# ALiBi attention, quantized gated FFN, plain attention, two local-attention GEGLU layers

A Trainium2 kernel in Tile, and a series of changes to it. Each change is traced through the code, then its result is given.

The kernel keeps the activations of eight batches in `xn` and `xs` and runs `attention`, `ffn0`, `attention` again and `ffn1` over them. Both attentions are software pipelines of steps: TensorE forms the scores in PSUM, VectorE reduces their maxima, ScalarE takes the exponentials sixteen steps later, and `values` accumulates the weighted sums in `u["av"]`. `ffn1` is a second pipeline over 64 chunks, four to an item, in which `proj`, `scores`, `sums` and `geglu` work on chunks of different age in one trip of `t`. Matmuls and transposes of these two pipelines, the ScalarE work of `ffn1` and the DMAs issued through `held` are pinned to program order by `tc.keep_in_program_order`. Other instructions are ordered by recorded dependences between tiles and by the slots of each pool's tags.

## The inputs

The reference program's inputs, by name, type and shape:

~~~text
L0_attn_x: float32 [8, 512, 128]
L0_attn_W_qkv: float32 [384, 128]
L0_attn_b_qkv: float32 [384]
L0_attn_W_out: float32 [128, 128]
L0_attn_b_out: float32 [128]
L0_ffn_w_gate: float32 [352, 128]
L0_ffn_w_up: float32 [352, 128]
L0_ffn_w_down: float32 [128, 352]
L1_attn_W_qkv: float32 [384, 128]
L1_attn_b_qkv: float32 [384]
L1_attn_W_proj: float32 [128, 128]
L1_attn_b_proj: float32 [128]
L1_ffn_wqkv: float32 [2, 128, 1536]
L1_ffn_q_scale: float32 [2, 64]
L1_ffn_k_scale: float32 [2, 64]
L1_ffn_wo: float32 [2, 512, 128]
L1_ffn_ln_g: float32 [2, 128]
L1_ffn_ln_b: float32 [2, 128]
L1_ffn_w1: float32 [2, 128, 682]
L1_ffn_b1: float32 [2, 682]
L1_ffn_w2: float32 [2, 341, 128]
L1_ffn_b2: float32 [2, 128]
~~~

## The kernel

This version passes the check below.

~~~python
from contextlib import ExitStack
import numpy as np
import concourse.bass as bass
import concourse.tile as tile
from concourse import mybir
from concourse._compat import with_exitstack
F32 = mybir.dt.float32
F32R = mybir.dt.float32r
BF16 = mybir.dt.bfloat16
I32 = mybir.dt.int32
AF = mybir.ActivationFunctionType
ALU = mybir.AluOpType
AX = mybir.AxisListType
PSUM = bass.MemoryType.PSUM
P = 128
B, S, D = 8, 512, 128
NT = S // P
G = 4
LN_EPS = 1e-5
C_ID, C_TRI, C_SEL, C_MASK0, C_MASK, C_ROT = 0, 128, 256, 512, 640, 768
C_ALL = C_ROT + 4 * NT * 64
W_Q, W_K, W_V, W_O, W_ALL = 0, 128, 256, 384, 512
NI = 352
F_ALL = 2 * 3 * P + NI
I_CH = [(0, 128), (128, 128), (256, 96)]
HID = 341
H_CH = [(0, 128), (128, 128), (256, 85)]
HEADS, DH, INNER = 8, 64, 512
@with_exitstack
def body(ctx, tc, x, consts, rows, wa0, wa1, acols, bo, wf, wqkv, wo, w1, w2, cols, b2r, qs, ks, out):
    nc = tc.nc
    outer = ctx.enter_context(tc.tile_pool(name="outer", bufs=1))
    xn = outer.tile([P, B * NT, D], F32, name="xn")
    xs = outer.tile([P, B * NT, D], F32, name="xs")
    cst = outer.tile([P, C_ROT], F32, name="cst")
    acol = outer.tile([P, 2, 4], F32, name="acol")
    rowq = outer.tile([16, S], F32R, name="rowq")
    rowk = outer.tile([17, S], F32R, name="rowk")
    sel = outer.tile([P, 2 * P], BF16, name="sel")
    tri = outer.tile([P, P], BF16, name="tri")
    wa = [outer.tile([P, W_ALL], F32, name=f"wa{i}") for i in range(2)]
    wqkv_s = outer.tile([P, 2, 3 * INNER], F32, name="wqkv_s")
    wo_s = outer.tile([P, 2, 4, D], F32, name="wo_s")
    w1_s = outer.tile([P, 2, 2 * HID], F32, name="w1_s")
    w2_s = outer.tile([P, 2, 3, D], F32, name="w2_s")
    cols_s = outer.tile([P, 2, 8], F32, name="cols_s")
    stats = outer.tile([P, B * NT, 2], F32, name="stats")
    xv = x.rearrange("b (c p) d -> p b c d", p=P)
    nc.sync.dma_start(out=cst[:, 0:C_MASK0], in_=consts[:, 0:C_MASK0])
    nc.sync.dma_start(out=xn[:, 0:NT, :], in_=xv[:, 0])
    nc.scalar.dma_start(out=wa[0], in_=wa0)
    nc.scalar.dma_start(out=acol, in_=acols)
    half = outer.tile([P, NT], F32, name="half")
    nc.vector.memset(half, -0.5)
    ident = cst[:, C_ID : C_ID + P]
    nc.vector.tensor_copy(sel, cst[:, C_SEL : C_SEL + 2 * P])
    nc.vector.tensor_copy(tri, cst[:, C_TRI : C_TRI + P])
    with tc.tile_pool(name="rw", bufs=1) as once:
        raw = once.tile([17, 2, S], F32, name="raw")
        nc.scalar.dma_start(out=raw, in_=rows)
        nc.vector.tensor_copy(rowq, raw[0:16, 0, :])
        nc.vector.tensor_copy(rowk, raw[:, 1, :])
    held = lambda **k: tc.keep_in_program_order(nc.sync.dma_start(**k))
    def load_late():
        for b in range(1, B):
            held(out=xn[:, b * NT : (b + 1) * NT, :], in_=xv[:, b])
        held(out=cst[:, C_MASK0:C_ROT], in_=consts[:, C_MASK0:C_ROT])
        held(out=wa[1], in_=wa1)
        held(out=wqkv_s, in_=wqkv.rearrange("l p f -> p l f"))
        held(out=wo_s, in_=wo.rearrange("l (c p) d -> p l c d", p=P))
        held(out=w1_s, in_=w1.rearrange("l p f -> p l f"))
        held(out=w2_s, in_=w2.rearrange("l (c p) d -> p l c d", p=P))
        held(out=cols_s, in_=cols)
    def add_and_stats(pool, ps, base, b, c0, n):
        i0 = b * NT + c0
        nc.vector.tensor_tensor(xs[:, i0 : i0 + n, :], ps, base[:, i0 : i0 + n, :], ALU.add)
        bn = pool.tile([P, n, 6], F32, tag="bn", name="bn", bufs=2)
        for c in range(n):
            nc.vector.bn_stats(bn[:, c, :], xs[:, i0 + c, :])
        for c in range(n):
            nc.vector.bn_aggr(stats[:, i0 + c, :], bn[:, c, :])
    def layernorm(pool, b, on_act=False):
        r = pool.tile([P, NT], F32, tag="rstd", name="rstd", bufs=2)
        nc.gpsimd.tensor_scalar_add(r, stats[:, b * NT : (b + 1) * NT, 1], LN_EPS)
        nc.gpsimd.tensor_tensor(r, r, half, ALU.pow)
        if on_act:
            m = pool.tile([P, NT], F32, tag="mr", name="mr", bufs=2)
            nc.gpsimd.tensor_tensor(m, stats[:, b * NT : (b + 1) * NT, 0], r, ALU.mult)
            nc.gpsimd.tensor_scalar_mul(m, m, -1.0)
            for c in range(NT):
                i = b * NT + c
                nc.scalar.activation(xn[:, i, :], xs[:, i, :], AF.Identity, bias=m[:, c : c + 1], scale=r[:, c : c + 1])
            return
        for c in range(NT):
            i = b * NT + c
            nc.gpsimd.tensor_scalar(
                xn[:, i, :], xs[:, i, :], stats[:, i, 0:1], r[:, c : c + 1], ALU.subtract, ALU.mult
            )
    def attention(li, alibi, qs_, ks_, late=None):
        w, col = wa[li], acol[:, li]
        mm = lambda *a, **k: tc.keep_in_program_order(nc.tensor.matmul(*a, **k))
        tr = lambda *a, **k: tc.keep_in_program_order(nc.tensor.transpose(*a, **k))
        with ExitStack() as st:
            pool = lambda name, bufs, **k: st.enter_context(tc.tile_pool(name=f"{name}{li}", bufs=bufs, **k))
            const, work = pool("ac", 1), pool("aw", 2)
            dram = pool("ad", 2, space=bass.MemoryType.DRAM)
            p_s, p_t, p_av = pool("as", 2, space=PSUM), pool("at", 3, space=PSUM), pool("aav", 1, space=PSUM)
            bank = lambda name: p_t.tile([P, S], F32, tag="t", name=name)
            bvb = const.tile([P, P], F32, name="bvb")
            nc.vector.tensor_copy(bvb, col[:, 3:4].broadcast_to([P, P]))
            crow = const.tile([P, P], F32, name="crow")
            nc.scalar.dma_start(out=crow, in_=bo[li].partition_broadcast(P))
            qb = const.tile([P, 1], F32, name="qb")
            nc.vector.tensor_tensor(qb, col[:, 0:1], col[:, 1:2], ALU.mult)
            va = []
            for i in range(2):
                v = const.tile([P, NT, 16, 32], F32, name=f"va{i}")
                nc.gpsimd.memset(v, 0.0)
                nc.gpsimd.memset(v[:, :, :, 8:9], 1.0)
                va.append(v)
            def begin_x(b, h):
                ps = bank("xt_ps")
                for c in range(NT):
                    tr(ps[:, c * P : (c + 1) * P], xn[:, b * NT + c, :], ident)
                h["xT"] = work.tile([P, S], F32, tag="xT", name="xT", bufs=1)
                nc.scalar.copy(h["xT"], ps)
            def begin_qk(b, h, n):
                ps = bank("qk_ps")
                mm(ps, lhsT=w[:, n * P : (n + 1) * P], rhs=h["xT"], start=True, stop=True)
                t = work.tile([P, S], F32, tag=f"x{n}", name="x", bufs=1)
                if n == 0:
                    nc.scalar.activation(t, ps, AF.Identity, bias=qb, scale=col[:, 0:1])
                else:
                    nc.scalar.activation(t, ps, AF.Identity, bias=col[:, 2:3])
                parts = work.tile([P, 2, S], F32R, tag=f"hl{n}", name="parts", bufs=1)
                hi, lo = parts[:, 0, :], parts[:, 1, :]
                nc.gpsimd.tensor_copy(hi, t)
                nc.gpsimd.tensor_tensor(lo, t, hi.bitcast(F32), ALU.subtract)
                far = dram.tile([2, 2, 64, S], F32R, tag=f"far{n}", name="far")
                for j in range(2):
                    nc.sync.dma_start(
                        out=far[j].bitcast(F32).rearrange("a c t -> c a t"), in_=parts[64 * j : 64 * j + 64].bitcast(F32)
                    )
                h["far", n] = far
            def load_qk(b, h, n, part):
                dst, pp = (qs_, ks_)[n][b % 2], slice(4 * part, 4 * part + 4)
                for j in range(2):
                    both = h["far", n][j].bitcast(F32).rearrange("a (p d) t -> a d p t", d=8)
                    for r in range(4):
                        at = 64 * j + 8 * r
                        nc.sync.dma_start(
                            out=dst[at : at + 8, pp].bitcast(F32), in_=both[r // 2 if n == 0 else r % 2][:, pp]
                        )
            def begin_v(b, h):
                h["o"] = work.tile([P, NT, P], F32, tag="o", name="o", bufs=3)
                ps = bank("v_ps").rearrange("p (c d) -> p c d", c=NT)
                for c in range(NT):
                    mm(ps[:, c, :], lhsT=h["xT"][:, c * P : (c + 1) * P], rhs=w[:, W_V : W_V + P], start=True, stop=True)
                nc.scalar.copy(va[b % 2][:, :, :, 0:8], ps.rearrange("p c (h d) -> p c h d", d=8))
            def with_bias(b):
                for c in range(NT):
                    nc.gpsimd.tensor_tensor(xs[:, b * NT + c, :], xn[:, b * NT + c, :], crow, ALU.add)
            def corrected(ps, lo, at, stop):
                for a in range(2):
                    for j in range(2):
                        r = slice(64 * j, 64 * j + 64)
                        mm(
                            ps[j][:, lo + 64 * a : lo + 64 * a + 64], lhsT=sel[r, a * P : (a + 1) * P],
                            rhs=tri[r, at : at + 64], start=False, stop=stop and a == 1, skip_group_check=True,
                        )
            def step(u, i, v, k):
                if u:
                    blk, pp = i // 2, i % 2
                    p, lo = 2 * u["g"] + pp, (i // 2) * P
                    q, kk = qs_[u["b"] % 2], ks_[u["b"] % 2]
                    both = p_s.tile([P, 2, S], F32, tag="s", name="s_ps")
                    ps = [both[:, j, :] for j in range(2)]
                    for j in range(2):
                        r = slice(64 * j, 64 * j + 63)
                        mm(
                            ps[j], lhsT=q[r, p, lo : lo + P], rhs=kk[r, p, :], start=True, stop=not alibi,
                            skip_group_check=True,
                        )
                    if alibi:
                        corrected(ps, lo, 0, True)
                if v:
                    vp, vlo = 2 * v["g"] + k % 2, (k // 2) * P
                    q, kk = qs_[v["b"] % 2], ks_[v["b"] % 2]
                    ts = [bank("t_ps") for j in range(2)]
                    for j in range(2):
                        r = slice(64 * j, 64 * j + 64)
                        mm(
                            ts[j], lhsT=kk[r, vp, vlo : vlo + P], rhs=q[r, vp, :], start=True, stop=not alibi,
                            skip_group_check=True,
                        )
                if u:
                    if i == 0:
                        u["m"] = work.tile([P, 2, 2, NT], F32, tag="m", name="m")
                    nc.vector.tensor_reduce(u["m"][:, :, pp, blk], both, AX.X, ALU.max)
                if v:
                    if alibi:
                        corrected(ts, vlo, 64, True)
                    for j in range(2):
                        e = work.tile([P, S], F32, tag="e", name="e", bufs=13)
                        nc.scalar.activation(e, ts[j], AF.Exp, scale=float(SLOPES[2 * vp + j]) if alibi else 1.0)
                        v["e"].append(e)
            def shift(u):
                ps = bank("m_ps")[0:16, 0:P]
                tr(ps, u["m"].rearrange("p j a c -> p (j a c)"), ident)
                mt = work.tile([16, P], F32R, tag="mt", name="mt")
                nc.scalar.copy(mt, ps)
                q, g = qs_[u["b"] % 2], u["g"]
                for j in range(2):
                    at = 64 * j + 63
                    nc.gpsimd.dma_start(
                        out=q[at : at + 1, 2 * g : 2 * g + 2, :].bitcast(F32).rearrange("o a (c t) -> o (a c) t", t=P),
                        in_=mt[8 * j : 8 * j + 8, :].bitcast(F32),
                    )
            def values(u, blk):
                if blk == 0:
                    u["av"] = p_av.tile([P, S], F32, tag="av", name="av")
                for r in range(4):
                    mm(
                        u["av"][32 * r : 32 * r + 32, :], lhsT=va[u["b"] % 2][:, blk, 4 * u["g"] + r, :],
                        rhs=u["e"][4 * blk + r], start=(blk == 0), stop=(blk == NT - 1),
                    )
                if blk == NT - 1:
                    u["avs"] = work.tile([P, S], F32, tag="avs", name="avs")
                    nc.scalar.copy(u["avs"], u["av"])
            def divide(u):
                ps = bank("o_ps").rearrange("p (n r c) -> p n r c", n=NT, r=4)
                for c in range(NT):
                    tr(ps[:, c, :, :].rearrange("p r c -> p (r c)"), u["avs"][:, c * P : (c + 1) * P], ident)
                den = work.tile([P, NT, 4], F32, tag="den", name="den")
                nc.vector.reciprocal(den, ps[:, :, :, 8])
                g = u["g"]
                nc.vector.tensor_tensor(
                    u["h"]["o"][:, :, g * 32 : (g + 1) * 32].rearrange("p c (r d) -> p c r d", d=8),
                    ps[:, :, :, 0:8],
                    den.unsqueeze(3).broadcast_to([P, NT, 4, 8]),
                    ALU.mult,
                )
                u["e"] = u["av"] = u["avs"] = None
            def end_o(h):
                ps = bank("ot_ps")
                for c in range(NT):
                    tr(ps[:, c * P : (c + 1) * P], h["o"][:, c, :], ident)
                h["oT"] = work.tile([P, S], F32, tag="oT", name="oT", bufs=1)
                nc.scalar.copy(h["oT"], ps)
            def end_y(b, h):
                ps = bank("y_ps").rearrange("p (c d) -> p c d", c=NT)
                for c in range(NT):
                    mm(
                        ps[:, c, :], lhsT=h["oT"][:, c * P : (c + 1) * P], rhs=w[:, W_O : W_O + P], start=True, stop=True
                    )
                add_and_stats(work, ps, xs, b, 0, NT)
                layernorm(work, b)
            LAG, NU = 16, 2 * NT
            todo = {}
            later = lambda s, f, *a: todo.setdefault(s, []).append((f, a))
            batch, units = [{} for _ in range(B)], []
            for n in range(B * G):
                b, g = divmod(n, G)
                units.append({"b": b, "g": g, "h": batch[b], "e": []})
                s, z = n * NU, n * NU + LAG
                later(s + 9, shift, units[n])
                later(z + 12, divide, units[n])
                for blk in range(NT):
                    later(z + 2 * blk + 4, values, units[n], blk)
                if g == 0 and b + 1 < B:
                    early = max(s - 10, 1)
                    later(early, begin_x, b + 1, batch[b + 1])
                    later(early + 2, begin_qk, b + 1, batch[b + 1], 0)
                    later(early + 4, begin_qk, b + 1, batch[b + 1], 1)
                    for part in range(2):
                        for j in range(2):
                            later(s + 6 + 12 * part + 2 * j, load_qk, b + 1, batch[b + 1], j, part)
                    later(s + 20, begin_v, b + 1, batch[b + 1])
                    later(s + 20, with_bias, b + 1)
                if g == G - 1:
                    later(z + 15, end_o, batch[b])
                    later(z + 18, end_y, b, batch[b])
            begin_x(0, batch[0])
            begin_qk(0, batch[0], 0)
            begin_qk(0, batch[0], 1)
            for part in range(2):
                for j in range(2):
                    load_qk(0, batch[0], j, part)
            begin_v(0, batch[0])
            ps = bank("c_ps")[:, 0:P]
            mm(ps, lhsT=bvb, rhs=w[:, W_O : W_O + P], start=True, stop=True)
            nc.vector.tensor_tensor(crow, ps, crow, ALU.add)
            with_bias(0)
            if late:
                late()
            for s in range(B * G * NU + LAG + 20):
                n, i = divmod(s, NU)
                m, k = divmod(s - LAG, NU)
                step(units[n] if n < B * G else None, i, units[m] if 0 <= m < B * G else None, k)
                for f, a in todo.pop(s, []):
                    f(*a)
            assert not todo
    def ffn0():
        with ExitStack() as st:
            pool = lambda name, bufs, **k: st.enter_context(tc.tile_pool(name=f"f{name}", bufs=bufs, **k))
            const, work = pool("c", 1), pool("w", 2)
            p_g, p_t = pool("g", 2, space=PSUM), pool("t", 4, space=PSUM)
            def quantized(src, n, tag):
                nb = n // 16
                blocks = lambda t: t.rearrange("p (n k) -> p n k", k=16)
                over = lambda t: t.unsqueeze(2).broadcast_to([P, nb, 16])
                tile_ = lambda name, w: work.tile([P, w], F32, tag=f"{name}{tag}", name=name)
                sc, inv, y, m = tile_("sc", nb), tile_("inv", nb), tile_("y", n), tile_("m", n)
                nc.vector.tensor_reduce(sc, blocks(src), AX.X, ALU.max, apply_absolute_value=True)
                nc.vector.tensor_scalar(sc, sc, float(np.float32(1.0) / np.float32(6.0)), 1e-12, ALU.mult, ALU.max)
                nc.vector.reciprocal(inv, sc)
                nc.vector.tensor_scalar_mul(inv, inv, 1.0 - 2.0**-23)
                nc.gpsimd.tensor_tensor(blocks(y), blocks(src), over(inv), ALU.mult)
                nc.vector.tensor_single_scalar(m.bitcast(I32), y.bitcast(I32), 0x7F800000, ALU.bitwise_and)
                nc.vector.tensor_scalar(m, m, 1.0, 1.5 * 2.0**22, ALU.max, ALU.mult)
                nc.vector.tensor_tensor(y, y, m, ALU.add)
                nc.vector.tensor_tensor(y, y, m, ALU.subtract)
                nc.gpsimd.tensor_tensor(blocks(y), blocks(y), over(sc), ALU.mult)
                return y
            wgu = const.tile([P, 2, NI], F32, name="wgu")
            wd = const.tile([P, 3, D], F32, name="wd")
            wraw = const.tile([P, F_ALL], F32, name="wraw")
            nc.sync.dma_start(out=wraw, in_=wf)
            for j in range(2):
                wq = quantized(wraw[:, j * 3 * P : (j + 1) * 3 * P], 3 * P, "w")
                ps = p_t.tile([P, 3 * P], F32, tag="tr", name="w_ps")
                for c in range(3):
                    nc.tensor.transpose(ps[:, c * P : (c + 1) * P], wq[:, c * P : (c + 1) * P], ident)
                nc.scalar.copy(wgu[:, j, :], ps[:, 0:NI])
            wq = quantized(wraw[:, 6 * P : F_ALL], NI, "w")
            ps = p_t.tile([P, 3, P], F32, tag="tr", name="wd_ps")
            for c, (at, n) in enumerate(I_CH):
                nc.tensor.transpose(ps[0:n, c, :], wq[:, at : at + n], ident)
            for c, (at, n) in enumerate(I_CH):
                nc.scalar.copy(wd[0:n, c, :], ps[0:n, c, :])
            def begin(b):
                return quantized(xn[:, b * NT : (b + 1) * NT, :].rearrange("p c d -> p (c d)"), S, "x")
            def gated(b, xq):
                ps = p_t.tile([P, S], F32, tag="tr", name="xq_ps")
                for c in range(NT):
                    nc.tensor.transpose(ps[:, c * P : (c + 1) * P], xq[:, c * P : (c + 1) * P], ident)
                xqT = work.tile([P, S], F32, tag="xqT", name="xqT")
                nc.scalar.copy(xqT, ps)
                hq = []
                for half in range(2):
                    h = work.tile([P, 2, NI], F32, tag="h", name="h")
                    for t in range(2):
                        c = 2 * half + t
                        gp = p_g.tile([P, NI], F32, tag="g", name="gp")
                        up = p_g.tile([P, NI], F32, tag="u", name="up")
                        for j, ps in enumerate((gp, up)):
                            nc.tensor.matmul(
                                ps, lhsT=xqT[:, c * P : (c + 1) * P], rhs=wgu[:, j, :], start=True, stop=True
                            )
                        si = work.tile([P, NI], F32, tag="si", name="si")
                        nc.scalar.activation(si, gp, AF.Silu)
                        nc.vector.tensor_tensor(h[:, t, :], up, si, ALU.mult)
                    hq.append(quantized(h.rearrange("p t i -> p (t i)"), 2 * NI, "h"))
                return hq
            def down(b, hq):
                for half in range(2):
                    hT = work.tile([P, 3, 2, P], F32, tag="hT", name="hT")
                    for c, (at, n) in enumerate(I_CH):
                        ps = p_t.tile([P, 2, P], F32, tag="tr", name="hq_ps")
                        for t in range(2):
                            nc.tensor.transpose(ps[0:n, t, :], hq[half][:, t * NI + at : t * NI + at + n], ident)
                        nc.scalar.copy(hT[0:n, c], ps[0:n])
                    yp = p_t.tile([P, 2, D], F32, tag="tr", name="yp")
                    for t in range(2):
                        for c, (at, n) in enumerate(I_CH):
                            nc.tensor.matmul(
                                yp[:, t, :], lhsT=hT[0:n, c, t, :], rhs=wd[0:n, c, :], start=(c == 0), stop=(c == 2)
                            )
                    add_and_stats(work, yp, xn, b, 2 * half, 2)
                layernorm(work, b, on_act=True)
            xq = begin(0)
            before = None
            for b in range(B):
                hq = gated(b, xq)
                if b + 1 < B:
                    xq = begin(b + 1)
                if before:
                    down(*before)
                before = (b, hq)
            down(*before)
    def ffn1():
        mm = lambda *a, **k: tc.keep_in_program_order(nc.tensor.matmul(*a, **k))
        tr = lambda *a, **k: tc.keep_in_program_order(nc.tensor.transpose(*a, **k))
        act = lambda *a, **k: tc.keep_in_program_order(nc.scalar.activation(*a, **k))
        copy = lambda *a: tc.keep_in_program_order(nc.scalar.copy(*a))
        with ExitStack() as st:
            pool = lambda name, bufs, **k: st.enter_context(tc.tile_pool(name=f"l{name}", bufs=bufs, **k))
            const = pool("c", 1)
            p_qk, p_s, p_b = pool("q", 1, space=PSUM), pool("s", 1, space=PSUM), pool("b", 4, space=PSUM)
            bank = lambda name: p_b.tile([P, S], F32, tag="b", name=name)
            tiles = lambda t: t.rearrange("p (c d) -> p c d", c=NT)
            heads = lambda t: t.rearrange("p (h d) -> p h d", h=HEADS)
            PAD, K = 64, 2 * B
            tab = const.tile([P, 2, 2, 2, NT, DH], F32, name="tab")
            identb = const.tile([P, P], BF16, name="identb")
            nc.vector.tensor_copy(identb, ident)
            mask = const.tile([P, 2, 4, P], BF16, name="mask")
            for i, at in enumerate((C_MASK0, C_MASK)):
                nc.vector.tensor_copy(mask[:, i], cst[:, at : at + P].unsqueeze(1).broadcast_to([P, 4, P]))
            b2 = const.tile([P, 2, D], F32, name="b2")
            for l in range(2):
                nc.sync.dma_start(out=b2[:, l, :], in_=b2r[l].partition_broadcast(P))
            kTs = []
            for i in range(2):
                t = const.tile([P, 4, PAD + S], F32, name=f"kT{i}")
                nc.gpsimd.memset(t[:, :, 0:PAD], 0.0)
                kTs.append(t)
            with tc.tile_pool(name="lr", bufs=1) as once:
                rot = once.tile([P, 4, NT, DH], F32, name="rot")
                nc.sync.dma_start(out=rot.rearrange("p a c d -> p (a c d)"), in_=consts[:, C_ROT:C_ALL])
                sc = once.tile([P, 2, 2, DH], F32, name="sc")
                for l in range(2):
                    nc.sync.dma_start(out=sc[:, l, 0, :], in_=qs[l].partition_broadcast(P))
                    nc.sync.dma_start(out=sc[:, l, 1, :], in_=ks[l].partition_broadcast(P))
                for l in range(2):
                    for n in range(2):
                        s = lambda a, z: sc[:, l, n, a:z].unsqueeze(1).broadcast_to([P, NT, z - a])
                        for k, a, z, by in ((0, 0, 64, (0, 64)), (1, 0, 32, (32, 64)), (1, 32, 64, (0, 32))):
                            nc.gpsimd.tensor_tensor(
                                tab[:, l, n, k, :, a:z], rot[:, 2 * n + k, :, a:z], s(*by), ALU.mult
                            )
            ps = bank("b1_ps")
            for l in range(2):
                for j in range(2):
                    for c, (at, n) in enumerate(H_CH):
                        i = 6 * l + 3 * j + c
                        w = w1_s[:, l, j * HID + at : j * HID + at + n]
                        mm(ps[0:n, i : i + 1], lhsT=w, rhs=cols_s[:, l, 7:8], start=True, stop=True)
                        nc.vector.tensor_tensor(
                            cols_s[0:n, l, 3 * j + c : 3 * j + c + 1], ps[0:n, i : i + 1],
                            cols_s[0:n, l, 3 * j + c : 3 * j + c + 1], ALU.add,
                        )
            for l in range(2):
                nc.gpsimd.tensor_scalar_mul(w1_s[:, l, :], w1_s[:, l, :], cols_s[:, l, 6:7])
            work = pool("w", 2)
            item = [{} for _ in range(K)]
            chunk = [{} for _ in range(NT * K)]
            def shifted(src, name):
                h = work.tile([P, NT, D], F32, tag=name, name=name, bufs=1)
                nc.gpsimd.memset(h[0:1, 0, 64:128], 0.0)
                for at, n in ((0, 112), (112, 15)):
                    nc.sync.dma_start(out=h[at + 1 : at + 1 + n, :, 64:128], in_=src[at : at + n, :, 64:128])
                nc.sync.dma_start(out=h[0:1, 1:NT, 64:128], in_=src[P - 1 : P, 0 : NT - 1, 64:128])
                nc.sync.dma_start(out=h[:, :, 0:64], in_=src[:, :, 0:64])
                return h
            def transposed(src, name, bufs):
                ps = bank(name)
                for c in range(NT):
                    tr(ps[:, c * P : (c + 1) * P], src[:, c, :], ident)
                t = work.tile([P, S], F32, tag=name, name=name, bufs=bufs)
                copy(t, ps)
                return t
            def rows_of(k):
                return slice((k % B) * NT, (k % B + 1) * NT)
            def proj(k, c, h):
                l = k // B
                if c == 0:
                    item[k]["ss"] = work.tile([P, NT, 2 * HEADS], F32, tag="ss", name="ss")
                ps = p_qk.tile([P, 2, INNER], F32, tag="qk", name="qk_ps")
                for n in range(2):
                    mm(
                        ps[:, n, :], lhsT=item[k]["hT"][:, c * P : (c + 1) * P],
                        rhs=wqkv_s[:, l, n * INNER : (n + 1) * INNER], start=True, stop=True,
                    )
                sq = work.tile([P, 2 * INNER], F32, tag="sq", name="sq", bufs=1)
                act(sq, ps.rearrange("p n f -> p (n f)"), AF.Square)
                r = work.tile([P, 2, INNER], F32, tag="r", name="r", bufs=6)
                t2 = work.tile([P, 2, INNER], F32, tag="t2", name="t2")
                for n in range(2):
                    cos, sin = (tab[:, l, n, i, c, :] for i in range(2))
                    nc.vector.tensor_tensor(
                        heads(r[:, n]), heads(ps[:, n]), cos.unsqueeze(1).broadcast_to([P, HEADS, DH]), ALU.mult
                    )
                    for a in (0, 32):
                        nc.vector.tensor_tensor(
                            heads(t2[:, n])[:, :, a : a + 32], heads(ps[:, n])[:, :, 32 - a : 64 - a],
                            sin[:, a : a + 32].unsqueeze(1).broadcast_to([P, HEADS, 32]), ALU.mult,
                        )
                nc.vector.tensor_reduce(
                    item[k]["ss"][:, c, :], sq.rearrange("p (h d) -> p h d", d=DH), AX.X, ALU.add
                )
                nc.gpsimd.tensor_tensor(r, r, t2, ALU.add)
                h["r"] = r
                if c == NT - 1:
                    inverse_root(k)
            def inverse_root(k):
                ss = item[k]["ss"].rearrange("p c h -> p (c h)")
                y, t = (work.tile([P, NT * 2 * HEADS], F32, tag=n, name=n) for n in ("nrm", "nt"))
                nc.vector.tensor_scalar_max(ss, ss, 1e-24)
                nc.vector.tensor_single_scalar(y.bitcast(I32), ss.bitcast(I32), 1, ALU.logical_shift_right)
                nc.vector.tensor_single_scalar(y.bitcast(I32), y.bitcast(I32), 0x7FFFFFFF, ALU.bitwise_xor)
                nc.vector.tensor_scalar_mul(y, y, 1.8352575e-20)
                for i in range(3):
                    nc.vector.scalar_tensor_tensor(t, ss, -0.5, y, ALU.mult, ALU.mult)
                    nc.vector.tensor_tensor(t, t, y, ALU.mult)
                    nc.vector.scalar_tensor_tensor(y, t, 1.5, y, ALU.add, ALU.mult)
                item[k]["nrm"] = y.rearrange("p (c n h) -> p c n h", c=NT, n=2)
            def k_norm(k, c, h):
                r = h["r"]
                nc.gpsimd.tensor_tensor(
                    heads(r[:, 1]), heads(r[:, 1]), item[k]["nrm"][:, c, 1, :].unsqueeze(2).broadcast_to([P, HEADS, DH]),
                    ALU.mult,
                )
            def operands(k, c, h):
                r = h.pop("r")
                h["qT"] = work.tile([P, 4, P], F32, tag="qT", name="qT")
                for n, dst in ((0, h["qT"]), (1, kTs[k % 2][:, :, PAD + c * P : PAD + (c + 1) * P])):
                    ps = tiles(bank("t_ps"))
                    for i in range(4):
                        tr(ps[:, i, :], r[:, n, i * P : (i + 1) * P], ident)
                    copy(dst, ps)
            def scores(k, c, h):
                kT, qT = kTs[k % 2], h.pop("qT")
                sp = [p_s.tile([P, 4, P], F32, tag=f"s{s}", name="sp") for s in range(2)]
                for s in range(2):
                    mm(sp[s], lhsT=identb, rhs=mask[:, min(c, 1)], start=True, stop=False, skip_group_check=True)
                for pr in range(4):
                    for s in range(2):
                        r = slice(64 * s, 64 * s + 64)
                        for w in range(2):
                            at = c * P + 64 * w
                            mm(
                                sp[s][64 * w : 64 * w + 64, pr, :], lhsT=qT[r, pr, 64 * w : 64 * w + 64],
                                rhs=kT[r, pr, at : at + P], start=False, stop=pr == 3 and w == 1, skip_group_check=True,
                            )
                m = work.tile([P, 2, 4], F32, tag="m", name="m")
                for s in range(2):
                    nc.vector.tensor_reduce(m[:, s, :], sp[s], AX.X, ALU.max)
                nq = item[k]["nrm"][:, c, 0, :].rearrange("p (r s) -> p s r", s=2)
                nc.vector.scalar_tensor_tensor(m, m, -1.0, nq, ALU.mult, ALU.mult)
                v_of(k, c, h)
                pw = work.tile([P, 2, 4, P], F32, tag="pw", name="pw", bufs=3)
                den = work.tile([P, 2, 4], F32, tag="den", name="den")
                for s in range(2):
                    for pr in range(4):
                        act(
                            pw[:, s, pr, :], sp[s][:, pr, :], AF.Exp, bias=m[:, s, pr : pr + 1],
                            scale=nq[:, s, pr : pr + 1], accum_out=den[:, s, pr : pr + 1],
                        )
                nc.vector.reciprocal(den, den)
                nc.gpsimd.tensor_tensor(
                    pw.rearrange("p s r k -> p (s r) k"), pw.rearrange("p s r k -> p (s r) k"),
                    den.rearrange("p s r -> p (s r)").unsqueeze(2).broadcast_to([P, HEADS, P]), ALU.mult,
                )
                h["pw"] = pw
            def v_of(k, c, h):
                ps = bank("v_ps")
                mm(
                    ps, lhsT=item[k]["hT"][:, c * P : (c + 1) * P],
                    rhs=wqkv_s[:, k // B, 2 * INNER : 3 * INNER], start=True, stop=True,
                )
                v = work.tile([P, INNER], F32, tag="v", name="v", bufs=4)
                even = work.tile([P, INNER], F32, tag="ve", name="ve", bufs=4)
                copy(v, ps)
                if c == 0:
                    nc.gpsimd.memset(even[0:64], 0.0)
                else:
                    nc.sync.dma_start(out=even[0:64], in_=item[k]["v"][64:128])
                nc.sync.dma_start(out=even[64:128], in_=v[0:64])
                item[k]["v"] = v
                h["v"] = (even, v)
            def weights_T(k, c, h):
                pw = h.pop("pw")
                h["pT"] = work.tile([P, 2, 4, P], F32, tag="pT", name="pT")
                for s in range(2):
                    ps = tiles(bank("p_ps"))
                    for pr in range(4):
                        tr(ps[:, pr, :], pw[:, s, pr, :], ident)
                    nc.vector.tensor_copy(h["pT"][:, s], ps)
            def values(k, c, h):
                v, pT = h.pop("v"), h.pop("pT")
                ps = tiles(bank("o_ps"))
                for pr in range(4):
                    for w in range(2):
                        for s in range(2):
                            n = 2 * pr + s
                            mm(
                                ps[64 * s : 64 * s + 64, pr, 64 * w : 64 * w + 64],
                                lhsT=v[w][:, n * DH : (n + 1) * DH], rhs=pT[:, s, pr, 64 * w : 64 * w + 64],
                                start=True, stop=True,
                            )
                h["oT"] = work.tile([P, 4, P], F32, tag="oT", name="oT")
                nc.vector.tensor_copy(h["oT"], ps)
            def sums(j, z):
                ps, adds = bank("y_ps"), []
                if 0 <= j < LAST:
                    (k, c), oT = divmod(j, NT), chunk[j].pop("oT")
                    for i in range(4):
                        mm(ps[:, 0:D], lhsT=oT[:, i, :], rhs=wo_s[:, k // B, i, :], start=(i == 0), stop=(i == 3))
                    adds.append((ps[:, 0:D], (k % B) * NT + c, xs if k >= B else xn))
                if 0 <= z < LAST:
                    (k, c), u = divmod(z, NT), item[z // NT]["u"]
                    for i, (at, n) in enumerate(H_CH):
                        mm(
                            ps[:, D : 2 * D], lhsT=u[0:n, i, c * P : (c + 1) * P], rhs=w2_s[0:n, k // B, i, :],
                            start=(i == 0), stop=(i == 2),
                        )
                    adds.append((ps[:, D : 2 * D], (k % B) * NT + c, xs))
                for y, i, to in adds:
                    nc.vector.tensor_tensor(xs[:, i, :], y, to[:, i, :], ALU.add)
                if z >= B * NT and z % NT == NT - 1:
                    finished(z // NT - B)
            def normed(k):
                l, h = k // B, shifted(xs[:, rows_of(k), :], "hn")
                x = xs[:, rows_of(k), :]
                st_ = work.tile([P, NT, 2], F32, tag="st", name="st")
                bn = work.tile([P, NT, 6], F32, tag="bnh", name="bnh")
                for c in range(NT):
                    nc.vector.bn_stats(bn[:, c, :], h[:, c, :])
                for c in range(NT):
                    nc.vector.bn_aggr(st_[:, c, :], bn[:, c, :])
                r = work.tile([P, NT], F32, tag="rh", name="rh")
                nc.gpsimd.tensor_scalar_add(r, st_[:, :, 1], LN_EPS)
                nc.gpsimd.tensor_tensor(r, r, half, ALU.pow)
                for c in range(NT):
                    nc.gpsimd.tensor_scalar(
                        h[:, c, :], h[:, c, :], st_[:, c, 0:1], r[:, c : c + 1], ALU.subtract, ALU.mult
                    )
                nc.gpsimd.tensor_tensor(x, x, b2[:, l, :].unsqueeze(1).broadcast_to([P, NT, D]), ALU.add)
                if l:
                    nc.gpsimd.tensor_tensor(x, x, xn[:, rows_of(k), :], ALU.add)
                item[k]["hn"] = h
            def normed_T(k):
                item[k]["nT"] = transposed(item[k].pop("hn"), "nT", 1)
            def geglu(k):
                l, nT = k // B, item[k]["nT"]
                u = work.tile([P, 3, S], F32, tag="u", name="u", bufs=1)
                for c, (at, n) in enumerate(H_CH):
                    gp, ap = bank("gp"), bank("ap")
                    for ps, o in ((gp, HID), (ap, 0)):
                        mm(ps[0:n], lhsT=w1_s[:, l, o + at : o + at + n], rhs=nT, start=True, stop=True)
                    act(u[0:n, c, :], gp[0:n], AF.Gelu, bias=cols_s[0:n, l, 3 + c : 4 + c])
                    nc.vector.scalar_tensor_tensor(
                        u[0:n, c, :], ap[0:n], cols_s[0:n, l, c : c + 1], u[0:n, c, :], ALU.add, ALU.mult
                    )
                item[k]["u"] = u
            def finished(b):
                bn = work.tile([P, NT, 6], F32, tag="bnf", name="bnf")
                for c in range(NT):
                    nc.vector.bn_stats(bn[:, c, :], xs[:, b * NT + c, :])
                for c in range(NT):
                    nc.vector.bn_aggr(stats[:, b * NT + c, :], bn[:, c, :])
                layernorm(work, b)
                nc.sync.dma_start(out=ov[:, b], in_=xn[:, b * NT : (b + 1) * NT, :])
            ov = out.rearrange("b (c p) d -> p b c d", p=P)
            def load(k):
                item[k]["h"] = shifted((xs if k >= B else xn)[:, rows_of(k), :], "hq")
            def load_T(k):
                item[k]["hT"] = transposed(item[k].pop("h"), "hT", 3)
            LAST = NT * K
            def at_(j, f):
                if 0 <= j < LAST:
                    f(*divmod(j, NT), chunk[j])
            load(0)
            load_T(0)
            for t in range(LAST + 15):
                k, c = divmod(t, NT)
                if c == 1 and k + 1 < K:
                    load(k + 1)
                at_(t - 5, operands)
                at_(t - 4, k_norm)
                at_(t - 7, weights_T)
                at_(t, proj)
                if c == 1 and 0 <= k - 3 < K:
                    normed_T(k - 3)
                at_(t - 5, scores)
                sums(t - 8, t - 15)
                at_(t - 7, values)
                if c == 3:
                    if k + 1 < K:
                        load_T(k + 1)
                    if 0 <= k - 2 < K:
                        normed(k - 2)
                if c == 2 and 0 <= k - 3 < K:
                    geglu(k - 3)
    with tc.tile_pool(name="ops", bufs=1) as ops:
        qs_, ks_ = ([ops.tile([P, 8, S], F32R, name=f"{n}{i}") for i in range(2)] for n in "qk")
        for i in range(2):
            nc.vector.memset(qs_[i].bitcast(F32), 0.0)
            nc.gpsimd.memset(ks_[i].bitcast(F32), 0.0)
        def constant_rows(i, start):
            for j in range(2):
                for t, at, src in ((ks_[i], 63, rowk[16:17]), (qs_[i], 32, rowq), (ks_[i], 32, rowk[0:16])):
                    n = src.shape[0]
                    start(
                        out=t[64 * j + at : 64 * j + at + n].bitcast(F32),
                        in_=src.bitcast(F32).unsqueeze(1).broadcast_to([n, 8, S]),
                    )
        def first_late():
            constant_rows(1, held)
            load_late()
        constant_rows(0, nc.sync.dma_start)
        attention(0, True, qs_, ks_, first_late)
        for i in range(2):
            for j in range(2):
                nc.gpsimd.memset(ks_[i][64 * j + 32 : 64 * j + 48].bitcast(F32), 0.0)
        ffn0()
        attention(1, False, qs_, ks_)
    ffn1()
SLOPES = np.power(np.float32(2.0), np.float32(8.0) * np.arange(0, -16, -1, dtype=np.float32) / np.float32(16)).astype(
    np.float32
)
def _constants():
    p, f = np.arange(P)[:, None], np.arange(P)[None, :]
    c = np.zeros((P, C_ALL), np.float32)
    c[:, C_ID : C_ID + P] = p == f
    i = p % 64
    c[:, C_TRI : C_TRI + 64] = -2.0 * np.maximum(f[:, 0:64] - i, 0)
    c[:, C_TRI + 64 : C_TRI + P] = -2.0 * np.maximum(i - f[:, 0:64], 0)
    for a in range(2):
        c[:, C_SEL + a * P : C_SEL + (a + 1) * P] = f == 64 * a + i
    seen = (f >= i) & (f <= i + 64)
    c[:, C_MASK : C_MASK + P] = np.where(seen, 0.0, -1e30)
    c[:, C_MASK0 : C_MASK0 + P] = np.where(seen & ((p >= 64) | (f >= 64)), 0.0, -1e30)
    half = np.arange(0, DH, 2, dtype=np.float32)
    inv_freq = np.float32(1.0) / np.float32(10000.0) ** (half / np.float32(DH))
    t = np.arange(S, dtype=np.float32)
    freqs = (t[:, None] * inv_freq[None, :]).astype(np.float64)
    base = (half + np.float32(0.4 * DH)) / np.float32(1.4 * DH)
    power = (t - S // 2) / np.float32(32.0)
    scale = base.astype(np.float64)[None, :] ** power.astype(np.float64)[:, None]
    cos, sin = np.cos(freqs), np.sin(freqs)
    for n, sc in enumerate((8.0 * scale, 1.0 / scale)):
        for k, (a, z) in enumerate(((cos, cos), (-sin, sin))):
            tab = np.concatenate([a * sc, z * sc], 1).reshape(NT, P, DH).transpose(1, 0, 2)
            at = C_ROT + (2 * n + k) * NT * DH
            c[:, at : at + NT * DH] = tab.reshape(P, NT * DH)
    at, blk = np.arange(S) - S // 2, np.arange(S) // 64
    rows = np.zeros((17, 2, S), np.float32)
    for n in range(8):
        sign = np.where(blk <= n, 1.0, -1.0)
        rows[n, 0], rows[8 + n, 0] = blk == n, (blk == n) * at
        rows[n, 1], rows[8 + n, 1] = sign * at, -sign
    rows[16, 1] = -1.0
    return c, rows
def _attention_layout(w_qkv, b_qkv, w_out):
    order = np.arange(P).reshape(8, 2, 8).transpose(1, 0, 2).reshape(-1)
    w = np.zeros((P, W_ALL), np.float32)
    w[:, W_Q : W_Q + P] = w_qkv[0:P][order].T
    w[:, W_K : W_K + P] = w_qkv[P : 2 * P][order].T
    w[:, W_V : W_V + P] = w_qkv[2 * P :].T
    w[:, W_O : W_O + P] = w_out.T
    c = np.zeros((P, 4), np.float32)
    c[:, 1], c[:, 2], c[:, 3] = b_qkv[0:P][order], b_qkv[P : 2 * P][order], b_qkv[2 * P :]
    return w, c, order // 8
def kernel(**inputs):
    import concourse.bacc as _bacc
    from concourse.bass_utils import run_bass_kernel_spmd as _run
    a = {k: np.ascontiguousarray(v) for k, v in inputs.items()}
    consts, dist = _constants()
    wa, acols = [], []
    for l, out_w in ((0, "L0_attn_W_out"), (1, "L1_attn_W_proj")):
        w, c, head = _attention_layout(a[f"L{l}_attn_W_qkv"], a[f"L{l}_attn_b_qkv"], a[out_w])
        c[:, 0] = 8.0**-0.5 / (SLOPES[head] if l == 0 else 1.0)
        wa.append(w)
        acols.append(c)
    wf = np.zeros((P, F_ALL), np.float32)
    for n, name in enumerate(("L0_ffn_w_gate", "L0_ffn_w_up")):
        for c, (at, rows) in enumerate(I_CH):
            wf[0:rows, (3 * n + c) * P : (3 * n + c + 1) * P] = a[name][at : at + rows]
    wf[:, 6 * P :] = a["L0_ffn_w_down"]
    w2 = np.zeros((2, 3 * P, D), np.float32)
    w2[:, 0:HID] = a["L1_ffn_w2"]
    cols = np.zeros((P, 2, 8), np.float32)
    for half in range(2):
        for c, (at, n) in enumerate(H_CH):
            cols[0:n, :, 3 * half + c] = a["L1_ffn_b1"][:, half * HID + at : half * HID + at + n].T
    for n, name in enumerate(("L1_ffn_ln_g", "L1_ffn_ln_b")):
        cols[:, :, 6 + n] = a[name].T
    given = {
        "x": a["L0_attn_x"], "consts": consts, "rows": dist, "wa0": wa[0], "wa1": wa[1],
        "acols": np.stack(acols, 1), "bo": np.stack([a["L0_attn_b_out"], a["L1_attn_b_proj"]]),
        "wf": wf, "wqkv": a["L1_ffn_wqkv"], "wo": a["L1_ffn_wo"], "w1": a["L1_ffn_w1"], "w2": w2,
        "cols": cols, "b2r": a["L1_ffn_b2"], "qs": a["L1_ffn_q_scale"], "ks": a["L1_ffn_k_scale"],
    }
    given = {f"in_{k}": np.ascontiguousarray(v) for k, v in given.items()}
    nc = _bacc.Bacc("TRN2", target_bir_lowering=False, num_devices=1)
    args = [nc.dram_tensor(k, v.shape, mybir.dt.from_np(v.dtype), kind="ExternalInput").ap() for k, v in given.items()]
    args.append(nc.dram_tensor("out", (B, S, D), F32, kind="ExternalOutput").ap())
    with tile.TileContext(nc) as tc:
        body(tc, *args)
    r = _run(nc, [given], core_ids=[0])
    return r.results[0]["out"]
~~~

## The check

Each version is built for the chip and then run in the instruction-level simulator with its race detector on. The run must end, and the outputs must be finite and agree with the reference within bounds. A version can fail by a data race (a PSUM bank conflict among them), a semaphore race, a deadlock, NaN or inf, wrong values, a read of memory that it has not written, or a refusal by the build. The simulator fills memory that was never written with NaN and refuses most reads of bytes that still belong to an earlier tile. Tile gives a tile its slot at its first write; tiles of one tag take their slots in the order in which the code first writes them, while other ready work may be reordered; a deadlock over slots is found when the kernel is built.

## Change 1, to the kernel above

~~~diff
--- before.py
+++ after.py
@@ -216,15 +216,16 @@
                         out=q[at : at + 1, 2 * g : 2 * g + 2, :].bitcast(F32).rearrange("o a (c t) -> o (a c) t", t=P),
                         in_=mt[8 * j : 8 * j + 8, :].bitcast(F32),
                     )
-            def values(u, blk):
-                if blk == 0:
+            def values(u, blk, part):
+                if blk == 0 and part == 0:
                     u["av"] = p_av.tile([P, S], F32, tag="av", name="av")
+                at = slice(part * S // 2, (part + 1) * S // 2)
                 for r in range(4):
                     mm(
-                        u["av"][32 * r : 32 * r + 32, :], lhsT=va[u["b"] % 2][:, blk, 4 * u["g"] + r, :],
-                        rhs=u["e"][4 * blk + r], start=(blk == 0), stop=(blk == NT - 1),
-                    )
-                if blk == NT - 1:
+                        u["av"][32 * r : 32 * r + 32, at], lhsT=va[u["b"] % 2][:, blk, 4 * u["g"] + r, :],
+                        rhs=u["e"][4 * blk + r][:, at], start=(blk == 0), stop=(blk == NT - 1), skip_group_check=True,
+                    )
+                if blk == NT - 1 and part == 1:
                     u["avs"] = work.tile([P, S], F32, tag="avs", name="avs")
                     nc.scalar.copy(u["avs"], u["av"])
             def divide(u):
@@ -266,7 +267,8 @@
                 later(s + 9, shift, units[n])
                 later(z + 12, divide, units[n])
                 for blk in range(NT):
-                    later(z + 2 * blk + 4, values, units[n], blk)
+                    for part in range(2):
+                        later(z + 2 * blk + 3 + part, values, units[n], blk, part)
                 if g == 0 and b + 1 < B:
                     early = max(s - 10, 1)
                     later(early, begin_x, b + 1, batch[b + 1])
@@ -634,7 +636,7 @@
                 item[k]["nT"] = transposed(item[k].pop("hn"), "nT", 1)
             def geglu(k):
                 l, nT = k // B, item[k]["nT"]
-                u = work.tile([P, 3, S], F32, tag="u", name="u", bufs=1)
+                u = work.tile([P, 3, S], F32, tag="u", name="u", bufs=2)
                 for c, (at, n) in enumerate(H_CH):
                     gp, ap = bank("gp"), bank("ap")
                     for ps, o in ((gp, HID), (ap, 0)):
@@ -673,16 +675,15 @@
                 at_(t, proj)
                 if c == 1 and 0 <= k - 3 < K:
                     normed_T(k - 3)
+                if c == 2 and 0 <= k - 3 < K:
+                    geglu(k - 3)
+                if c == 3 and k + 1 < K:
+                    load_T(k + 1)
                 at_(t - 5, scores)
                 sums(t - 8, t - 15)
                 at_(t - 7, values)
-                if c == 3:
-                    if k + 1 < K:
-                        load_T(k + 1)
-                    if 0 <= k - 2 < K:
-                        normed(k - 2)
-                if c == 2 and 0 <= k - 3 < K:
-                    geglu(k - 3)
+                if c == 3 and 0 <= k - 2 < K:
+                    normed(k - 2)
     with tc.tile_pool(name="ops", bufs=1) as ops:
         qs_, ks_ = ([ops.tile([P, 8, S], F32R, name=f"{n}{i}") for i in range(2)] for n in "qk")
         for i in range(2):
~~~

It splits each attention `values` call into two column halves issued one step apart, each half starting its own accumulation at `blk == 0`, gives `u` two buffers, and moves `geglu` and `load_T` ahead of `scores` and `sums`. Two things are to be checked: whether each half of `u["av"]` sums all four blocks, and whether `geglu` can write its `u` while `sums` still needs the previous one.

`u["av"]` is `[P, S]` in F32: 2 KiB per partition, one PSUM bank, and each `r` writes one 32-partition quadrant of it. Block 0 runs part 0 at step `z + 3` and part 1 at `z + 4`, both with `start=(blk == 0)`. The Trainium skill (PSUM — Partial Sum Buffer) states that such a start clears the written-bits of the whole bank on the quadrants written. Part 1 thus clears the bits of columns 0 to 255, and block 1, part 0 at `z + 5` overwrites them. Keys 0 to 127 vanish from the sums of queries 0 to 255.

At `t = 4k + 2`, `geglu(k - 3)` takes the `u` slot of item `k - 5`, last read at `t = 4k - 2`. Item `k - 4`, which `sums` reads in that trip, keeps the other slot, so this place holds.

The lost block also feeds column 8, the denominator. `SLOPES[0]` is 1, so query 0 of head 0 keeps only keys with a distance penalty of 128 or more, under a maximum taken over all 512 keys. Such exponentials underflow, the sum is 0, and `nc.vector.reciprocal(den, ps[:, :, :, 8])` yields infinity.

Verdict: it produces NaN or inf.

Result: the version produced NaN or inf.

~~~text
NonfiniteError: den_781 has 264 nonfinite elements, 1.611328125%
~~~

## Change 2, to the kernel above

~~~diff
--- before.py
+++ after.py
@@ -104,7 +104,7 @@
             pool = lambda name, bufs, **k: st.enter_context(tc.tile_pool(name=f"{name}{li}", bufs=bufs, **k))
             const, work = pool("ac", 1), pool("aw", 2)
             dram = pool("ad", 2, space=bass.MemoryType.DRAM)
-            p_s, p_t, p_av = pool("as", 2, space=PSUM), pool("at", 3, space=PSUM), pool("aav", 1, space=PSUM)
+            p_s, p_t, p_av = pool("as", 3, space=PSUM), pool("at", 4, space=PSUM), pool("aav", 1, space=PSUM)
             bank = lambda name: p_t.tile([P, S], F32, tag="t", name=name)
             bvb = const.tile([P, P], F32, name="bvb")
             nc.vector.tensor_copy(bvb, col[:, 3:4].broadcast_to([P, P]))
@@ -123,7 +123,7 @@
                 for c in range(NT):
                     tr(ps[:, c * P : (c + 1) * P], xn[:, b * NT + c, :], ident)
                 h["xT"] = work.tile([P, S], F32, tag="xT", name="xT", bufs=1)
-                nc.scalar.copy(h["xT"], ps)
+                nc.vector.tensor_copy(h["xT"], ps)
             def begin_qk(b, h, n):
                 ps = bank("qk_ps")
                 mm(ps, lhsT=w[:, n * P : (n + 1) * P], rhs=h["xT"], start=True, stop=True)
@@ -181,8 +181,6 @@
                             ps[j], lhsT=q[r, p, lo : lo + P], rhs=kk[r, p, :], start=True, stop=not alibi,
                             skip_group_check=True,
                         )
-                    if alibi:
-                        corrected(ps, lo, 0, True)
                 if v:
                     vp, vlo = 2 * v["g"] + k % 2, (k // 2) * P
                     q, kk = qs_[v["b"] % 2], ks_[v["b"] % 2]
@@ -194,9 +192,12 @@
                             skip_group_check=True,
                         )
                 if u:
+                    if alibi:
+                        corrected(ps, lo, 0, True)
                     if i == 0:
                         u["m"] = work.tile([P, 2, 2, NT], F32, tag="m", name="m")
-                    nc.vector.tensor_reduce(u["m"][:, :, pp, blk], both, AX.X, ALU.max)
+                    for j in range(2):
+                        nc.vector.tensor_reduce(u["m"][:, j, pp, blk : blk + 1], ps[j], AX.X, ALU.max)
                 if v:
                     if alibi:
                         corrected(ts, vlo, 64, True)
~~~

It raises the `p_s` and `p_t` buffer counts to three and four, moves the `xT` copy to VectorE, issues the score corrections after the `ts` matmuls, and reduces each half of `both` separately. Two things are to be checked: whether the attention's PSUM pools fit in eight banks together, and whether each `tensor_reduce` reads its `ps[j]` after `corrected` has completed it.

`both` is `p_s.tile([P, 2, S], F32, tag="s", name="s_ps")`: 2 × 512 × 4 bytes are 4 KiB per partition, two banks of 2 KiB. `pool("as", 3, space=PSUM)` asks for three such slots, which is six banks. Every tile of `p_t` is the `[P, S]` F32 tile of `bank`, one bank, and `pool("at", 4, space=PSUM)` asks for four, 8 KiB. `av` needs one more. The old counts gave 4 + 3 + 1 = 8 banks; the new ones give 6 + 4 + 1 = 11. After `p_s` two banks remain, so the four of `at0` cannot be placed and `p_av` is never reached.

`corrected(ps, lo, 0, True)` now follows the `ts` matmuls but stands ahead of both reductions. Its matmuls go through `mm`, so TensorE runs them after the `start=True` matmuls on `ps`. `ts` lies in other banks, whose starts leave the written-bits of `ps[j]` alone. Each `tensor_reduce` reads the `ps[j]` that the corrections write, and that dependence orders it. This place is sound, but the build stops at the PSUM pools.

Verdict: the build refuses it.

Result: the version was refused by the build.

~~~text
ValueError: Not enough space for pool "at0" with 8 kb per partition, max_allocated=0 in MemoryType.PSUM. There was 2 banks left
  Pool allocated at kernel.py:104
  line 792, in kernel: body(tc, *args)
~~~

## Change 3, to the kernel above

~~~diff
--- before.py
+++ after.py
@@ -104,7 +104,7 @@
             pool = lambda name, bufs, **k: st.enter_context(tc.tile_pool(name=f"{name}{li}", bufs=bufs, **k))
             const, work = pool("ac", 1), pool("aw", 2)
             dram = pool("ad", 2, space=bass.MemoryType.DRAM)
-            p_s, p_t, p_av = pool("as", 2, space=PSUM), pool("at", 3, space=PSUM), pool("aav", 1, space=PSUM)
+            p_s, p_t, p_av = pool("as", 3, space=PSUM), pool("at", 4, space=PSUM), pool("aav", 1, space=PSUM)
             bank = lambda name: p_t.tile([P, S], F32, tag="t", name=name)
             bvb = const.tile([P, P], F32, name="bvb")
             nc.vector.tensor_copy(bvb, col[:, 3:4].broadcast_to([P, P]))
@@ -123,7 +123,7 @@
                 for c in range(NT):
                     tr(ps[:, c * P : (c + 1) * P], xn[:, b * NT + c, :], ident)
                 h["xT"] = work.tile([P, S], F32, tag="xT", name="xT", bufs=1)
-                nc.scalar.copy(h["xT"], ps)
+                nc.vector.tensor_copy(h["xT"], ps)
             def begin_qk(b, h, n):
                 ps = bank("qk_ps")
                 mm(ps, lhsT=w[:, n * P : (n + 1) * P], rhs=h["xT"], start=True, stop=True)
@@ -173,16 +173,13 @@
                     blk, pp = i // 2, i % 2
                     p, lo = 2 * u["g"] + pp, (i // 2) * P
                     q, kk = qs_[u["b"] % 2], ks_[u["b"] % 2]
-                    both = p_s.tile([P, 2, S], F32, tag="s", name="s_ps")
-                    ps = [both[:, j, :] for j in range(2)]
+                    ps = [p_s.tile([P, S], F32, tag="s", name="s_ps") for j in range(2)]
                     for j in range(2):
                         r = slice(64 * j, 64 * j + 63)
                         mm(
                             ps[j], lhsT=q[r, p, lo : lo + P], rhs=kk[r, p, :], start=True, stop=not alibi,
                             skip_group_check=True,
                         )
-                    if alibi:
-                        corrected(ps, lo, 0, True)
                 if v:
                     vp, vlo = 2 * v["g"] + k % 2, (k // 2) * P
                     q, kk = qs_[v["b"] % 2], ks_[v["b"] % 2]
@@ -194,9 +191,12 @@
                             skip_group_check=True,
                         )
                 if u:
+                    if alibi:
+                        corrected(ps, lo, 0, True)
                     if i == 0:
                         u["m"] = work.tile([P, 2, 2, NT], F32, tag="m", name="m")
-                    nc.vector.tensor_reduce(u["m"][:, :, pp, blk], both, AX.X, ALU.max)
+                    for j in range(2):
+                        nc.vector.tensor_reduce(u["m"][:, j, pp, blk : blk + 1], ps[j], AX.X, ALU.max)
                 if v:
                     if alibi:
                         corrected(ts, vlo, 64, True)
@@ -634,7 +634,7 @@
                 item[k]["nT"] = transposed(item[k].pop("hn"), "nT", 1)
             def geglu(k):
                 l, nT = k // B, item[k]["nT"]
-                u = work.tile([P, 3, S], F32, tag="u", name="u", bufs=1)
+                u = work.tile([P, 3, S], F32, tag="u", name="u", bufs=2)
                 for c, (at, n) in enumerate(H_CH):
                     gp, ap = bank("gp"), bank("ap")
                     for ps, o in ((gp, HID), (ap, 0)):
@@ -673,16 +673,15 @@
                 at_(t, proj)
                 if c == 1 and 0 <= k - 3 < K:
                     normed_T(k - 3)
+                if c == 2 and 0 <= k - 3 < K:
+                    geglu(k - 3)
+                if c == 3 and k + 1 < K:
+                    load_T(k + 1)
                 at_(t - 5, scores)
                 sums(t - 8, t - 15)
                 at_(t - 7, values)
-                if c == 3:
-                    if k + 1 < K:
-                        load_T(k + 1)
-                    if 0 <= k - 2 < K:
-                        normed(k - 2)
-                if c == 2 and 0 <= k - 3 < K:
-                    geglu(k - 3)
+                if c == 3 and 0 <= k - 2 < K:
+                    normed(k - 2)
     with tc.tile_pool(name="ops", bufs=1) as ops:
         qs_, ks_ = ([ops.tile([P, 8, S], F32R, name=f"{n}{i}") for i in range(2)] for n in "qk")
         for i in range(2):
~~~

It gives each score half its own `s` tile, deepens `p_s` and `p_t`, moves the `xT` copy to VectorE, delays the score corrections, double-buffers `u`, and moves `geglu` and `load_T` earlier. Two things are to be checked: whether three `s` slots serve two tiles a step without a circular wait, and whether `sums` still reads the right `u` after the newer `geglu` is issued.

Each `s` tile is now `[P, S]` F32, one bank, so the three pools take 3 + 4 + 1 = 8 banks. A step writes two `s` tiles; the next step's first takes the third slot and its second needs the slot of the earlier `ps[0]`. The `tensor_reduce` of that `ps[0]` frees it. It needs its own step's matmuls and `corrected`, all earlier in the pinned TensorE order, and a slot of `m`. Of the two `m` slots, unit n's is freed by `shift` at step `8n + 9`, ahead of unit n + 2 at `8n + 16`. The `ts` matmuls in between use `t` slots freed by ScalarE and VectorE reads of earlier TensorE work. No wait leads back to a later matmul.

At `t = 4k + 2`, `geglu(k - 3)` precedes `sums`, whose `z = 4(k - 4) + 3` is the last chunk of item `k - 4`. The read is `item[z // NT]["u"]`, chosen by item. The new tile takes the slot of item `k - 5`, last read at `t = 4k - 2`, so item `k - 4` keeps its own `u` until that read. `load_T(k + 1)` at `t = 4k + 3` takes the `hT` slot of item `k - 2`, last read by `v_of` at `t = 4k`.

Verdict: it passes the check.

Result: the version passed the check.

## Change 4, on top of change 3

~~~diff
--- before.py
+++ after.py
@@ -246,7 +246,7 @@
                 for c in range(NT):
                     tr(ps[:, c * P : (c + 1) * P], h["o"][:, c, :], ident)
                 h["oT"] = work.tile([P, S], F32, tag="oT", name="oT", bufs=1)
-                nc.scalar.copy(h["oT"], ps)
+                nc.vector.tensor_copy(h["oT"], ps)
             def end_y(b, h):
                 ps = bank("y_ps").rearrange("p (c d) -> p c d", c=NT)
                 for c in range(NT):
~~~

It moves the copy of the transposed attention output from PSUM into `h["oT"]` in `end_o` from ScalarE to VectorE. Two things are to be checked: whether `end_y`'s matmuls read `h["oT"]` only after the VectorE copy has written it, and whether the `ot_ps` bank of tag `t` is released without a circular wait against pinned TensorE work.

`end_o` of batch b runs at step `32b + 55`: four pinned transposes fill `ot_ps`, and `nc.vector.tensor_copy(h["oT"], ps)` moves it to SBUF. `end_y` runs at `32b + 58` and passes slices of `h["oT"]` as `lhsT`. The copy writes and the matmuls read one tile, so the recorded read-after-write dependence makes TensorE wait for VectorE. `oT` has one slot, and its next write is at `32b + 87`, 29 steps after those matmuls. The values stay F32, and VectorE may read PSUM.

The copy itself waits for the four transposes and for the `oT` slot, which `end_y` of the previous batch frees at step `32b + 26`. Tag `t` has four slots, and any `t` tile that takes the `ot_ps` slot after it has its TensorE work pinned behind these transposes. VectorE is not pinned in this loop, and its `tensor_reduce` and `divide` work also waits for no TensorE work that comes later in the pinned order. The copy can therefore run and release the bank, and no wait leads back to it.

Verdict: it passes the check.

Result: the version passed the check.

## Change 5, on top of change 4

~~~diff
--- before.py
+++ after.py
@@ -173,7 +173,8 @@
                     blk, pp = i // 2, i % 2
                     p, lo = 2 * u["g"] + pp, (i // 2) * P
                     q, kk = qs_[u["b"] % 2], ks_[u["b"] % 2]
-                    ps = [p_s.tile([P, S], F32, tag="s", name="s_ps") for j in range(2)]
+                    both = p_s.tile([P, 2, S], F32, tag="s", name="s_ps")
+                    ps = [both[:, j, :] for j in range(2)]
                     for j in range(2):
                         r = slice(64 * j, 64 * j + 63)
                         mm(
~~~

It replaces the two one-bank score tiles of each attention step with one `both` tile that spans two banks, leaving the buffer counts of `p_s`, `p_t` and `p_av` as they are. Two things are to be checked: whether each `tensor_reduce` sees the finished scores of its own half of `both`, and whether the three PSUM pools fit in eight banks together.

`ps = [both[:, j, :] for j in range(2)]` makes each half 512 F32 columns, 2 KiB, one whole bank of `both`. The `start=True` matmul and the later `corrected(ps, lo, 0, True)` go through `mm`, so TensorE runs them in that order, and the `ts` matmuls between them start in banks of tag `t`. The `tensor_reduce` for each j stands after the corrections and reads `ps[j]`, the bytes they wrote; the recorded dependence makes it wait. This place holds.

The pools are still `pool("as", 3, space=PSUM)`, `pool("at", 4, space=PSUM)` and `pool("aav", 1, space=PSUM)`. In the version it starts from, an `s` tile was one bank, giving 3 + 4 + 1 = 8. Now `p_s.tile([P, 2, S], F32, tag="s", name="s_ps")` is 4 KiB, two banks, and three slots take six. Two banks of the eight are left. `p_t` needs four slots of one bank, 8 KiB per partition, and does not fit; the total would be 6 + 4 + 1 = 11. The build cannot place `at0` and stops there, before `p_av` is considered.

Verdict: the build refuses it.

Result: the version was refused by the build.

~~~text
ValueError: Not enough space for pool "at0" with 8 kb per partition, max_allocated=0 in MemoryType.PSUM. There was 2 banks left
  Pool allocated at kernel.py:104
  line 791, in kernel: body(tc, *args)
~~~

## Change 6, on top of change 4

~~~diff
--- before.py
+++ after.py
@@ -634,7 +634,7 @@
                 item[k]["nT"] = transposed(item[k].pop("hn"), "nT", 1)
             def geglu(k):
                 l, nT = k // B, item[k]["nT"]
-                u = work.tile([P, 3, S], F32, tag="u", name="u", bufs=2)
+                u = work.tile([P, 3, S], F32, tag="u", name="u", bufs=1)
                 for c, (at, n) in enumerate(H_CH):
                     gp, ap = bank("gp"), bank("ap")
                     for ps, o in ((gp, HID), (ap, 0)):
~~~

It returns the `u` tile of `geglu` to one buffer while `geglu` and `load_T` stay ahead of `scores` and `sums` in the loop. Two things are to be checked: whether three `hT` buffers cover every item still read when `load_T` writes the next, and whether the last `sums` read of the old `u` can run before `geglu` needs its slot.

At `t = 4k + 3`, `load_T(k + 1)` writes a new `hT` ahead of `scores`, whose chunk `t - 5` is `4(k - 1) + 2`. Items `k - 1`, `k` and `k + 1` need slots; item `k - 2` was last read by `v_of` at `t = 4k`. Three buffers cover this.

At `t = 18`, `geglu(1)` comes before `sums(10, 3)`. That call has `z = 3`, the last chunk of item 0, so item 0's `u` still holds the only slot of `u`. `geglu(1)` issues `gp` and `ap` for each of three chunks. Two pairs fill the four slots of tag `b`. The first `Gelu` must write the new `u`, so it waits for the slot; each `scalar_tensor_tensor` reads what `Gelu` writes, so it waits too. No `gp` or `ap` is released.

The third `gp` needs a fifth `b` slot, and its matmul blocks the pinned TensorE order. Behind it stand the matmuls of `sums(10, 3)` that would release the old `u`. The circle is closed: `u` waits for `sums`, `sums` for the third `gp`, that `gp` for a `b` slot, and the slot for `Gelu`, which waits for `u`.

Verdict: it deadlocks.

Result: the version deadlocked.

~~~text
DeadlockException: Deadlock detected!
Tile hq_16538 (needed by I-16539, InstMemset from kernel.py::450) is waiting for a slot of tag 'hq' (without tag= or offset=, a tile's tag is its name) of pool 'lw' (bufs=1); all of that tag's slots are held by hq_16003.
Tile hn_16934 (needed by I-16935, InstMemset from kernel.py::450) is waiting for a slot of tag 'hn' (without tag= or offset=, a tile's tag is its name) of pool 'lw' (bufs=1); all of that tag's slots are held by hn_16399.
Tile u_16172 (needed by I-16177, InstActivation from kernel.py::394) is waiting for a slot of tag 'u' (without tag= or offset=, a tile's tag is its name) of pool 'lw' (bufs=1); all of that tag's slots are held by u_15641.
[cut]
~~~
